# A change to a kernel

A Trainium2 kernel in raw Bass. Each change is traced through the code before it is run; then its result is given, and at the end why.

## The inputs

From the reference program:

~~~python
kernel_name = 'mk_decoder_postln_d2_seqx_r4_eb6af3'
~~~

The reference program's inputs, by name, type and shape:

~~~text
x: float32 [16, 256, 256]
ctx_1024: float32 [16, 256, 256]
mask_1x1xSxS2_ik0: int32 [1, 1, 256, 256]
L0_attn_ln1_g: float32 [256]
L0_attn_ln1_b: float32 [256]
L0_attn_ln2_g: float32 [256]
L0_attn_ln2_b: float32 [256]
L0_attn_tm_k: float32 [256]
L0_attn_tm_v: float32 [256]
L0_attn_tm_r: float32 [256]
L0_attn_time_decay: float32 [256]
L0_attn_time_first: float32 [256]
L0_attn_Wk: float32 [256, 256]
L0_attn_Wv: float32 [256, 256]
L0_attn_Wr: float32 [256, 256]
L0_attn_Wo: float32 [256, 256]
L0_attn_fm_k: float32 [256]
L0_attn_fm_r: float32 [256]
L0_attn_Fk: float32 [1024, 256]
L0_attn_Fr: float32 [256, 256]
L0_attn_Fv: float32 [256, 1024]
L0_xattn_w_q: float32 [256, 256]
L0_xattn_b_q: float32 [256]
L0_xattn_w_k: float32 [256, 256]
L0_xattn_b_k: float32 [256]
L0_xattn_w_v: float32 [256, 256]
L0_xattn_b_v: float32 [256]
L0_xattn_w_o: float32 [256, 256]
L0_xattn_b_o: float32 [256]
L0_ffn_router_w: float32 [7, 256]
L0_ffn_w_gate: float32 [7, 256, 1024]
L0_ffn_w_up: float32 [7, 256, 1024]
L0_ffn_w_down: float32 [7, 1024, 256]
L0_ffn_sw_gate: float32 [1, 256, 1024]
L0_ffn_sw_up: float32 [1, 256, 1024]
L0_ffn_sw_down: float32 [1, 1024, 256]
L1_attn_Wq: float32 [256, 256]
L1_attn_gq: float32 [256]
L1_attn_bq: float32 [256]
L1_attn_Wk: float32 [256, 256]
L1_attn_gk: float32 [256]
L1_attn_bk: float32 [256]
L1_attn_Wv: float32 [256, 256]
L1_attn_gv: float32 [256]
L1_attn_bv: float32 [256]
L1_attn_Wp: float32 [256, 256]
L1_attn_bp: float32 [256]
L1_xattn_Wq: float32 [256, 256]
L1_xattn_bq: float32 [256]
L1_xattn_Wk: float32 [256, 256]
L1_xattn_bk: float32 [256]
L1_xattn_Wv: float32 [256, 256]
L1_xattn_bv: float32 [256]
L1_xattn_Wo: float32 [256, 256]
L1_xattn_bo: float32 [256]
L1_ffn_gate_w: bfloat16 [32, 256]
L1_ffn_bias: float32 [32]
L1_ffn_W1: bfloat16 [32, 256, 128]
L1_ffn_W3: bfloat16 [32, 256, 128]
L1_ffn_W2: bfloat16 [32, 128, 256]
L1_ffn_sw1: bfloat16 [128, 256]
L1_ffn_sw3: bfloat16 [128, 256]
L1_ffn_sw2: bfloat16 [256, 128]
~~~

## The kernel

This version passes the check below. Parts that the changes do not touch are left out, as marked.

~~~python
from contextlib import ExitStack
import numpy as np
import concourse.bass as bass
from concourse import mybir
F32 = mybir.dt.float32
BF16 = mybir.dt.bfloat16
F32R = mybir.dt.float32r
I32 = mybir.dt.int32
U32 = mybir.dt.uint32
ALU = mybir.AluOpType
ACT = mybir.ActivationFunctionType
AX = mybir.AxisListType
P = 128
B, S, D = 16, 256, 256
N = B * S
KC = D // P
TB = S // P
U = 2
STEPS = B // U
NBLK = N // P
HEADS, DH = 16, 16
HPC = P // DH
QUADS = HEADS // 4
F = 1024
FC = F // P
E0, K0 = 7, 2
E0P = 8
# ... lines 28 to 37 stand in the diff
NEG = -1e30
EXP_MAX = 80.0
SCALE = 1.0 / DH ** 0.5
FAR = float(1 << 17)
DVE_STEPS = [25, 41]
# ... lines 43 to 48 left out
class Steps:
    def __init__(self, eng, sem, i, per):
        self.eng, self.sem, self.base, self.n, self.per = eng, sem, i * per, 0, per
    def mark(self, ins):
        self.n += 1
        ins.then_inc(self.sem, 1)
        return self.n
    def after(self, n):
        self.eng.wait_ge(self.sem, self.base + n)
    def do(self, ins):
        self.after(self.mark(ins))
    def close(self):
        assert self.n == self.per, (self.n, self.per)
class Store:
    def __init__(self):
        self.stage_sems = []
    def semaphore(self, nc, name):
        self.stage_sems.append(nc.alloc_semaphore(name=name))
        return self.stage_sems[-1]
# ... lines 68 to 76 left out
def seq(u, i):
    return U * i + u
# ... lines 79 to 83 left out
def setup_stage(nc, st, d):
    with ExitStack() as ctx:
        selrow = ctx.enter_context(nc.sbuf_tensor("setup_selrow", [P, HEADS, P], F32))
        loaded = st.semaphore(nc, "consts_loaded")
        zeroed = st.semaphore(nc, "consts_zeroed")
        shaped = st.semaphore(nc, "consts_shaped")
        padded = st.semaphore(nc, "slots_zeroed")
        decay = st.semaphore(nc, "decay_ready")
        block = ctx.enter_context(nc.Block())
        @block.sync
        def _(sp):
            sp.dma_start(st.vecs[:], d["vecs"]).then_inc(loaded, 16)
# ... lines 96 to 111 stand in the diff
            pool.memset(st.ident[:], 0.0).then_inc(zeroed, 1)
            pool.memset(st.lower[:], 1.0).then_inc(zeroed, 1)
            pool.memset(st.ones[:], 1.0).then_inc(zeroed, 1)
            pool.memset(st.hmask[:], 1.0).then_inc(zeroed, 1)
            pool.memset(selrow[:], 1.0).then_inc(zeroed, 1)
            pool.memset(st.eps[:], EPS).then_inc(zeroed, 1)
            pool.memset(st.blk[:], SCALE).then_inc(zeroed, 1)
            pool.memset(st.neghalf[:], -0.5).then_inc(zeroed, 1)
            pool.iota(st.iota[:], pattern=[[1, E1]], base=0, channel_multiplier=0,
                      allow_small_or_imprecise_dtypes=True).then_inc(zeroed, 1)
            pool.iota(st.base1[:], pattern=[[CAP1, E1]], base=0, channel_multiplier=0,
# ... lines 123 to 135 left out
            blk = st.blk[:].rearrange("p (h r) -> p h r", r=DH)
            pool.affine_select(out=blk, in_=blk, compare_op=ALU.is_ge, fill=0.0, base=0,
                               pattern=[[-DH, HPC], [0, DH]], channel_multiplier=1).then_inc(shaped, 1)
            pool.wait_ge(shaped, 6)
            pool.affine_select(out=blk, in_=blk, compare_op=ALU.is_ge, fill=0.0, base=DH - 1,
# ... lines 141 to 146 left out
        @block.scalar
        def _(act):
            act.wait_ge(loaded, 32)
            n = 2 * VECS.index("L0_attn_time_decay")
            act.activation(st.w[:], st.vecs[:, n:n + KC], ACT.Exp).then_inc(decay, 1)
        @block.vector
        def _(dve):
            dve.memset(st.macc0[:], 0.0).then_inc(decay, 1)
            dve.memset(st.macc1[:], 0.0).then_inc(decay, 1)
            dve.wait_ge(decay, 3)
            dve.wait_ge(zeroed, 11)
            dve.tensor_scalar(st.w[:], st.w[:], -1.0, None, ALU.mult).then_inc(decay, 1)
            dve.wait_ge(decay, 4)
def pool_rstd(pool, st, var, rstd, u, var_ready, rstd_ready, eps_added, count):
    pool.wait_ge(var_ready, count)
    pool.tensor_tensor(rstd[:, u, :], var[:, u, :, 1], st.eps[:, 0:TB], ALU.add).then_inc(eps_added, 1)
    pool.wait_ge(eps_added, count)
    pool.tensor_tensor(rstd[:, u, :], rstd[:, u, :], st.neghalf[:, 0:TB], ALU.pow).then_inc(rstd_ready, 1)
def dve_stats(dve, st, steps, x, stats, var, u, var_ready):
# ... lines 166 to 168 left out
    dve.sem_inc(st.dve_passed, 1)
    dve.bn_aggr(var[:, u, 0, :], stats[:, u, 0, :])
    dve.bn_aggr(var[:, u, 1, :], stats[:, u, 1, :]).then_inc(var_ready, 1)
# ... lines 172 to 176 left out
def rwkv_stage(nc, st, d):
    with ExitStack() as ctx:
        def sb(name, shape, dt=F32):
            return ctx.enter_context(nc.sbuf_tensor("rw_" + name, shape, dt))
        def sem(name):
            return st.semaphore(nc, "rw_" + name)
# ... lines 183 to 204 left out
        stats = [sb(f"stats{n}", [P, U, TB, 6]) for n in range(3)]
        var = [sb(f"var{n}", [P, U, TB, 2]) for n in range(3)]
        rstd = [sb(f"rstd{n}", [P, U, TB]) for n in range(3)]
# ... lines 208 to 211 left out
        x_loaded = [sem(f"x_loaded{u}") for u in range(U)]
        var_ready = [sem(f"var{n}_ready") for n in range(3)]
        rstd_ready = [sem(f"rstd{n}_ready") for n in range(3)]
        eps_added = [sem(f"eps{n}_added") for n in range(3)]
# ... lines 216 to 226 left out
        block = ctx.enter_context(nc.Block())
# ... lines 228 to 241 left out
        def _(sp):
            for u in range(U):
                sp.dma_start(x[:, u], xv[:, TB * u:TB * u + TB, :]).then_inc(x_loaded[u], 16)
            for t, n in ((wk, "L0_attn_Wk"), (wv, "L0_attn_Wv"), (wr, "L0_attn_Wr"), (wo, "L0_attn_Wo"),
                         (fk, "L0_attn_Fk"), (fr, "L0_attn_Fr"), (fv, "L0_attn_Fv")):
                sp.dma_start(t[:], col(d[n])).then_inc(w_loaded, 16)
            with sp.Fori(0, STEPS - 1) as i:
                for u in range(U):
                    sp.wait_ge(x_free, seq(u, i) + 1)
                    sp.dma_start(x[:, u], xv[:, bass.ds(TB * seq(u, i + 1), TB), :]).then_inc(x_loaded[u], 16)
        @block.gpsimd
        def _(pool):
            def rstd_of(u, i, n):
                pool_rstd(pool, st, var[n], rstd[n], u, var_ready[n], rstd_ready[n], eps_added[n], seq(u, i) + 1)
            def half(p, d, a, n):
                on(d, rstd_of, 1)
                on(n, rstd_of, 0)
                on(d, rstd_of, 2)
            all_halves(pool, half)
        @block.tensor
        def _(pe):
# ... lines 263 to 325 left out
        def _(act):
# ... lines 327 to 364 left out
        def _(dve):
# ... lines 366 to 372 left out
            def stats1(u, i, s):
                dve.wait_ge(x_loaded[u], 16 * i + 16)
                dve_stats(dve, st, s, x[:, u], stats[0], var[0], u, var_ready[0])
            def normal1(u, i):
                dve.wait_ge(rstd_ready[0], seq(u, i) + 1)
                dve_normalize(dve, nrm[:, u], x[:, u], var[0], rstd[0], u).then_inc(norm1, 1)
# ... lines 379 to 442 left out
            def normal2(u, i):
                dve.wait_ge(rstd_ready[1], seq(u, i) + 1)
                dve_normalize(dve, nrm[:, u], x2[:, u], var[1], rstd[1], u).then_inc(norm2, 1)
            def channel_blend(u, i, s):
# ... lines 447 to 449 left out
                dve.sem_inc(x_free, 1)
            def add_channel(u, i, s):
# ... lines 452 to 454 left out
                dve.sem_inc(kv_taken, 1)
# ... lines 456 to 458 left out
            def normal3(u, i):
                dve.wait_ge(rstd_ready[2], seq(u, i) + 1)
# ... lines 461 to 476 left out
            dve.sem_inc(kv_taken, 1)
            all_halves(dve, half)
            dve.wait_ge(x1_ready, B)
def xattn_stage(nc, st, d, layer):
# ... lines 481 to 488 left out
    with ExitStack() as ctx:
        def sb(name, shape, dt=F32):
            return ctx.enter_context(nc.sbuf_tensor(pre + name, shape, dt))
        def sem(name):
            return st.semaphore(nc, pre + name)
# ... lines 494 to 513 left out
        xn = sb("xn", [P, TB, D])
        stats = sb("stats", [P, U, TB, 6])
        var = sb("var", [P, U, TB, 2])
        rstd = sb("rstd", [P, U, TB])
# ... lines 518 to 530 left out
        dst = sb("dst", [P, U, TB, topk], U32)
        if masked:
            count, tiles, first = sb("count", [P, E0P]), sb("tiles", [P, E0P]), sb("first", [P, E0P])
# ... lines 534 to 538 left out
        ps = ctx.enter_context(nc.psum_tensor(pre + "ps", [P, U, 4, 512], F32))
# ... lines 540 to 555 left out
        varr, rstdr, epsr, xn_ready = sem("var_ready"), sem("rstd_ready"), sem("eps_added"), sem("xn_ready")
        rt_ready, rT_ready, lg_ready = sem("rt_ready"), sem("rT_ready"), sem("lg_ready")
        earg_ready, e_ready = sem("earg_ready"), sem("e_ready")
        hit_ready, pos_ready, dst_ready = sem("hit_ready"), sem("pos_ready"), sem("dst_ready")
        kept, xn_free = sem("kept"), sem("xn_free")
        sent = sem("rows_sent")
        stored = sem("rows_stored")
        a_steps, d_steps = sem("dve_query_steps"), sem("dve_output_steps")
# ... lines 564 to 570 stand in the diff
        def quad(q, u, j):
            return q[:, u, j // 2, 4 * (j % 2):4 * (j % 2) + 4]
        def all_halves(eng, half):
            half((0, 0), None, (1, 0))
            with eng.Fori(0, STEPS - 1) as i:
                half((1, i), (0, i), (0, i + 1))
                half((0, i + 1), (1, i), (1, i + 1))
            half((1, STEPS - 1), (0, STEPS - 1), None)
            half(None, (1, STEPS - 1), None)
        @block.sync
        def _(sp):
            for u in range(U):
                sp.dma_start(cx[:, u], ctx_v[:, :, S * u:S * u + S]).then_inc(cx_loaded[u], 16)
            for t, n in ((wq, wq_n), (wk, wk_n), (wv, wv_n), (wo, wo_n)):
                sp.dma_start(t[:], col(d[n])).then_inc(w_loaded, 16)
            sp.dma_start(rows[:], d["rows"][first_row:first_row + 2, :].partition_broadcast(P)).then_inc(w_loaded, 16)
            if masked:
                sp.dma_start(mi[:, 0], d["mask"].rearrange("(t p) k -> p t k", p=P)).then_inc(mask_loaded, 16)
                sp.dma_start(mi[:, 1], d["mask_t"].rearrange("(t p) k -> p t k", p=P)).then_inc(mask_loaded, 16)
                sp.wait_ge(preset, 3)
                sp.dma_start(wg[:, :, 0:experts], col(d["L0_ffn_router_w"])).then_inc(w_loaded, 16)
            else:
                sp.dma_start(wg_bf[:], col(d["L1_ffn_gate_w"])).then_inc(w_loaded, 16)
            def load(u, i):
                sp.wait_ge(qkv_ready, seq(u, i - 1) + 1)
                sp.dma_start(cx[:, u], ctx_v[:, :, bass.ds(S * seq(u, i), S)]).then_inc(cx_loaded[u], 16)
            def store(u, i):
                sp.wait_ge(xn_ready, seq(u, i) + 1)
                sp.dma_start(shared_v[:, bass.ds(TB * seq(u, i), TB), :], xn[:]).then_inc(stored, 16)
            with sp.Fori(1, STEPS) as i:
                for u in range(U):
                    load(u, i)
                    if not masked:
                        store(u, i - 1)
            if not masked:
                for u in range(U):
                    store(u, STEPS - 1)
        @block.gpsimd
        def _(pool):
            def rows_in(u, i):
                pool.tensor_copy(xin[:, u], st.res[:, bass.ds(TB * seq(u, i), TB), :]).then_inc(xin_ready, 1)
# ... lines 612 to 618 left out
            def normalized(u, i):
                pool.wait_ge(xn_ready, seq(u, i) + 1)
                pool.sem_inc(st.pool_passed, 1)
            def rows_out(u, i):
                here = bass.ds(TB * seq(u, i), TB)
                pool.tensor_copy(st.res[:, here, :], xn[:]).then_inc(kept, 1)
            def slots_out(u, i):
                here = bass.ds(TB * seq(u, i), TB)
                pool.wait_ge(dst_ready, seq(u, i) + 2)
                pool.sem_inc(st.pool_passed, 1)
# ... lines 629 to 632 left out
                else:
                    pool.tensor_copy(st.slot1[:, here, :], dst[:, u]).then_inc(kept, 1)
# ... lines 635 to 641 left out
            def slots_sent(u, i):
                if not masked:
                    pool.wait_ge(sent, 16 * TB * topk * (seq(u, i) + 1))
                    pool.wait_ge(stored, 16 * (seq(u, i) + 1))
                pool.wait_ge(kept, (4 if masked else 3) * (seq(u, i) + 1))
                pool.sem_inc(xn_free, 1)
            pool.sem_inc(xn_free, 1)
# ... lines 649 to 662 left out
        def _(pe):
# ... lines 664 to 751 left out
            def turn_rows(u, i):
                pe.wait_ge(xn_ready, seq(u, i) + 1)
                turn(bank(u, 2), xn).then_inc(rt_ready, 1)
# ... lines 755 to 810 left out
        def _(act):
# ... lines 812 to 876 left out
        def _(dve):
# ... lines 878 to 894 left out
            dve.sem_inc(dst_ready, 1)
# ... lines 896 to 901 left out
            def masked_queries(u, i):
# ... lines 903 to 911 left out
                dve.sem_inc(ql_ready, 1)
# ... lines 913 to 934 left out
            def normalize(u, i):
                dve.wait_ge(rstdr, seq(u, i) + 1)
                dve.wait_ge(xn_free, seq(u, i) + 1)
                dve_normalize(dve, xn, y[:, u], var, rstd, u).then_inc(xn_ready, 1)
            def choose(u, i, s):
# ... lines 940 to 950 left out
                dve.sem_inc(st.dve_passed, 1)
# ... lines 952 to 954 left out
                dve.sem_inc(st.dve_passed, 1)
# ... lines 956 to 1070 left out
def moe0_stage(nc, st, d):
    with ExitStack() as ctx:
        def sb(name, shape, dt=F32):
            return ctx.enter_context(nc.sbuf_tensor("m0_" + name, shape, dt))
        def sem(name):
            return st.semaphore(nc, "m0_" + name)
# ... lines 1077 to 1079 left out
        idx = sb("idx", [P, TB, K0], U32)
# ... lines 1081 to 1090 left out
        hi_ready, w_ready = sem("w_hi_ready"), sem("w_ready")
        padded, idx_ready, scattered = sem("slots_padded"), sem("idx_ready"), sem("rows_scattered")
        x_ready, t_ready, xh_ready, xl_ready = sem("x_ready"), sem("t_ready"), sem("xh_ready"), sem("xl_ready")
        gu_ready, silu_ready, h_ready = sem("gu_ready"), sem("silu_ready"), sem("h_ready")
        down_done, y_taken, y_stored = sem("down_done"), sem("y_taken"), sem("y_stored")
        steps = sem("dve_steps")
        block = ctx.enter_context(nc.Block())
# ... lines 1098 to 1116 left out
        def _(sp):
            def pad(row):
                sp.dma_start(rows(st.xs0, row), st.zero[:].unsqueeze(1).to_broadcast([P, TB, D])).then_inc(padded, 16)
            def pad_behind(e):
                pad(sp.value_load(st.end0[0:1, e:e + 1], min_val=0, max_val=TILES0_MAX * S))
            total = all_tiles(sp)
            for e in range(0, E0, 2):
                pad_behind(e)
            sp.wait_ge(padded, 16 * len(range(0, E0, 2)))
            for e in range(1, E0, 2):
                pad_behind(e)
            pad(total * S)
            sp.sem_inc(y_stored, 1)
            sp.wait_ge(t_ready, TILES_SHARED)
            sp.wait_ge(scattered, 16 * TB * K0 * TILES_SHARED)
            sp.dma_start(x[:], rows(st.xs0, 0)).then_inc(x_ready, 16)
            with sp.Fori(0, total) as j:
                sp.wait_ge(t_ready, TILES_SHARED + j + 1)
                sp.dma_start(x[:], rows(st.xs0, (j + 1) * S)).then_inc(x_ready, 16)
                sp.wait_ge(y_taken, TILES_SHARED + j + 2)
                sp.dma_start(rows(st.ys0, j * S), y[:]).then_inc(y_stored, 16)
            sp.wait_ge(y_stored, 16 * total + 1)
            sp.sem_inc(st.sp_passed, 1)
        @block.gpsimd
        def _(pool):
            def split(e, b, free):
                pool.wait_ge(down_done, free)
                pool.wait_ge(raw_loaded, 16 * 3 * (e + 1))
                pool.sem_inc(st.pool_passed, 1)
# ... lines 1146 to 1151 left out
            def split_lo(e, b, n):
                pool.wait_ge(hi_ready, 3 * e + n + 1)
                pool.tensor_tensor(w_lo[:, b, n], raw[:, n], w_hi[:, b, n].bitcast(F32), ALU.subtract).then_inc(w_ready, 1)
            def send(t):
                pool.tensor_copy(x[:], st.res[:, bass.ds(TB * t, TB), :]).then_inc(x_ready, 16)
                pool.tensor_copy(idx[:], st.slot0[:, bass.ds(TB * t, TB), :]).then_inc(idx_ready, 1)
                pool.wait_ge(idx_ready, t + 1)
                pool.wait_ge(x_ready, 16 * (t + 1))
                if isinstance(t, int) and t == 0:
                    pool.wait_ge(padded, 16 * (E0 + 1))
                pool.sem_inc(st.pool_passed, 1)
                for n in range(TB):
                    for j in range(K0):
                        pool.indirect_dma_start(
                            out=st.xs0, out_offset=bass.IndirectOffsetOnAxis(ap=idx[:, n, j:j + 1], axis=0),
                            in_=x[:, n, :], in_offset=None).then_inc(scattered, 16)
                pool.wait_ge(scattered, 16 * TB * K0 * (t + 1))
            def send_next(t):
                pool.wait_ge(t_ready, t)
                pool.sem_inc(st.pool_passed, 1)
# ... lines 1172 to 1189 left out
        def _(pe):
# ... lines 1191 to 1227 left out
            def expert(e, b, more):
                first, count = tiles_of(pe, e)
                pe.wait_ge(w_ready, 3 * (e + 1))
                pe.sem_inc(st.pe_passed, 1)
# ... lines 1232 to 1235 left out
        def _(act):
            load_raw(act, 0, shared_loaded)
            for n in range(3):
                act.wait_ge(shared_loaded[n], 16)
                act.activation(w_hi[:, 0, n], raw[:, n], ACT.Copy).then_inc(first_hi, 1)
            def part(t):
                act.wait_ge(t_ready, t + 1)
                act.activation(x_hi[:], xp[:], ACT.Copy).then_inc(xh_ready, 1)
            def tile(t):
                for m in range(FC):
                    act.wait_ge(gu_ready, FC * t + m + 1)
                    act.activation(sg[:, m % 4, :], gu[:, m % 4, 0, :], ACT.Silu).then_inc(silu_ready, 1)
                part(t + 1)
            part(0)
            act.wait_ge(first_lo, 3)
            load_raw(act, 1, 3 * [raw_loaded])
            with act.Fori(0, TILES_SHARED) as t:
                tile(t)
            def expert(e, b, more):
                first, count = tiles_of(act, e)
                if more:
                    act.wait_ge(w_ready, 3 * (e + 1))
                    act.sem_inc(st.act_passed, 1)
                    load_raw(act, e + 2, 3 * [raw_loaded])
                with act.Fori(0, count) as k:
                    tile(TILES_SHARED + first + k)
            over_experts(act, expert)
        @block.vector
        def _(dve):
            dve.sem_inc(y_taken, 1)
# ... lines 1266 to 1286 left out
            def expert(e, b, more):
                first, count = tiles_of(dve, e)
                with dve.Fori(0, count) as k:
                    hidden(TILES_SHARED + first + k)
                    dve.wait_ge(y_stored, 16 * (first + k) + 1)
                    dve.tensor_copy(y[:], yp[:, :, 0:D]).then_inc(y_taken, 1)
            over_experts(dve, expert)
def attn1_stage(nc, st, d):
    with ExitStack() as ctx:
        def sb(name, shape, dt=F32):
            return ctx.enter_context(nc.sbuf_tensor("a1_" + name, shape, dt))
        def sem(name):
            return st.semaphore(nc, "a1_" + name)
# ... lines 1300 to 1304 left out
        yr = sb("yr", [P, U, TB, K0, D])
        idx = sb("idx", [P, U, TB, K0], U32)
        xn = sb("xn", [P, U, TB, D])
# ... lines 1308 to 1316 left out
        stats = sb("stats", [P, U, TB, 6])
        var = sb("var", [P, U, TB, 2])
        rstd = sb("rstd", [P, U, TB])
# ... lines 1320 to 1323 left out
        yr_loaded = [sem(f"yr_loaded{u}") for u in range(U)]
        idx_ready, summed = sem("idx_ready"), sem("summed")
        varr, rstdr, epsr, xn_ready = sem("var_ready"), sem("rstd_ready"), sem("eps_added"), sem("xn_ready")
# ... lines 1327 to 1333 left out
        steps, steps2 = sem("dve_steps"), sem("dve_steps2")
        block = ctx.enter_context(nc.Block())
        @block.sync
        def _(sp):
            sp.dma_start(rows[:], d["rows"][len(ROWS) - 1:, :].partition_broadcast(P)).then_inc(w_loaded, 16)
            for t, n in zip(w + [wp], ("L1_attn_Wq", "L1_attn_Wk", "L1_attn_Wv", "L1_attn_Wp")):
                sp.dma_start(t[:], col(d[n])).then_inc(w_loaded, 16)
        @block.gpsimd
        def _(pool):
            def gather(i, u, start):
                pool.tensor_copy(idx[:, u], st.slot0[:, bass.ds(TB * U * i + TB * u, TB), :]).then_inc(idx_ready, 1)
                pool.wait_ge(idx_ready, start)
                pool.sem_inc(st.pool_passed, 1)
                for t in range(TB):
                    for j in range(K0):
                        pool.indirect_dma_start(
                            out=yr[:, u, t, j, :], out_offset=None, in_=st.ys0,
                            in_offset=bass.IndirectOffsetOnAxis(ap=idx[:, u, t, j:j + 1], axis=0)).then_inc(yr_loaded[u], 16)
            for u in range(U):
                gather(0, u, u + 1)
            with pool.Fori(0, STEPS - 1) as i:
                for u in range(U):
                    pool_rstd(pool, st, var, rstd, u, varr, rstdr, epsr, U * i + u + 1)
                for u in range(U):
                    pool.wait_ge(summed, U * i + u + 1)
                    pool.sem_inc(st.pool_passed, 1)
# ... lines 1360 to 1370 left out
        def _(pe):
# ... lines 1372 to 1377 left out
            with pe.Fori(0, STEPS) as i:
                for u in range(U):
                    pe.wait_ge(xn_ready, U * i + u + 1)
                    turn(bank(u, 0), xn[:, u]).then_inc(t_ready, 1)
# ... lines 1382 to 1390 left out
            pe.wait_ge(kept, B + 1)
# ... lines 1392 to 1419 left out
        def _(act):
            act.sem_inc(kept, 1)
            with act.Fori(0, STEPS) as i:
# ... lines 1423 to 1425 left out
                for u in range(U):
                    act.wait_ge(proj_ready, U * i + u + 1)
                    act.sem_inc(st.act_passed, 1)
# ... lines 1429 to 1432 left out
            act.wait_ge(kept, B + 1)
# ... lines 1434 to 1447 left out
        def _(dve):
            with dve.Fori(0, STEPS) as i:
                s = Steps(dve, steps, i, U * 7)
                for u in range(U):
                    blk = TB * U * i + TB * u
                    dve.wait_ge(yr_loaded[u], 16 * TB * K0 * (i + 1))
# ... lines 1454 to 1460 left out
                    dve.sem_inc(summed, 1)
                    dve_stats(dve, st, s, acc[:, u], stats, var, u, varr)
                for u in range(U):
                    dve.wait_ge(rstdr, U * i + u + 1)
                    s.mark(dve_normalize(dve, xn[:, u], acc[:, u], var, rstd, u))
                    s.after(s.n)
                    dve.sem_inc(st.dve_passed, 1)
                    dve.tensor_copy(st.res[:, bass.ds(TB * U * i + TB * u, TB), :], xn[:, u]).then_inc(xn_ready, 1)
                for u in range(U):
                    dve.wait_ge(kept, U * i + u + 2)
                    dve.sem_inc(st.dve_passed, 1)
# ... lines 1472 to 1476 left out
            dve.wait_ge(counted, B)
# ... lines 1478 to 1492 left out
            dve.sem_inc(out_ready, 1)
            with dve.Fori(0, STEPS) as i:
                s = Steps(dve, steps2, i, U * 4)
# ... lines 1496 to 1500 left out
                for u in range(U):
                    s.mark(dve.tensor_tensor(xn[:, u], st.res[:, bass.ds(TB * U * i + TB * u, TB), :],
                                             rows[:].to_broadcast([P, TB, D]), ALU.add))
                for u in range(U):
                    dve.wait_ge(vv_ready, U * i + u + 1)
                    dve.tensor_tensor(vvb[:, u], bank(u, 1)[:, :, 0:P],
                                      st.blk[:].unsqueeze(1).to_broadcast([P, KC, P]), ALU.mult).then_inc(vvb_ready, 1)
                for u in range(U):
                    dve.wait_ge(y_ready, U * i + u + 1)
                    s.after(s.n)
                    s.do(dve.tensor_tensor(xn[:, u], xn[:, u], bank(u, 3), ALU.add))
                    dve_stats(dve, st, s, xn[:, u], stats, var, u, var2)
                for u in range(U):
                    dve.wait_ge(rstd2, U * i + u + 1)
                    dve_normalize(dve, st.res[:, bass.ds(TB * U * i + TB * u, TB), :], xn[:, u], var, rstd,
# ... lines 1516 to 1522 stand in the diff
        def sem(name):
            return st.semaphore(nc, "m1_" + name)
        w1_all = sb("w1_all", [P, E1 + 1, KC, I1], BF16)
        w3_all = sb("w3_all", [P, E1 + 1, KC, I1], BF16)
        w2_all = sb("w2_all", [P, E1 + 1, D], BF16)
# ... lines 1528 to 1535 left out
        ps = ctx.enter_context(nc.psum_tensor("m1_ps", [P, U, 4, 512], F32))
        def bank(u, n):
            return ps[:, u, n, :].rearrange("p (a b) -> p a b", a=2)
        first_loaded, pair_loaded = sem("first_loaded"), sem("pair_loaded")
        w_ready, w2_ready = sem("w_ready"), sem("w2_ready")
        x_loaded, y_stored = [sem(f"x_loaded{u}") for u in range(U)], [sem(f"y_stored{u}") for u in range(U)]
# ... lines 1542 to 1548 stand in the diff
        def tile_rows(dram, t):
            return dram[bass.ds(S * t, S), :].rearrange("(n p) c -> p n c", p=P)
        @block.sync
        def _(sp):
            w1v = d["L1_ffn_W1"].rearrange("e (k p) n -> p e k n", p=P)
            w3v = d["L1_ffn_W3"].rearrange("e (k p) n -> p e k n", p=P)
            w2v = d["L1_ffn_W2"].rearrange("e p n -> p e n")
            def load_weights(e, n, loaded):
                for k in range(KC):
                    sp.dma_start(w1_all[:, bass.ds(e, n), k, :], w1v[:, bass.ds(e, n), k, :]).then_inc(loaded, 16)
                    sp.dma_start(w3_all[:, bass.ds(e, n), k, :], w3v[:, bass.ds(e, n), k, :]).then_inc(loaded, 16)
                sp.dma_start(w2_all[:, bass.ds(e, n), :], w2v[:, bass.ds(e, n), :]).then_inc(loaded, 16)
            def load_pair(i):
                sp.wait_ge(pair_loaded, 16 * LOADS * (i - EARLY) + 1)
                load_weights(U * i, U, pair_loaded)
            for u in range(U):
                sp.dma_start(x[:, u], tile_rows(st.xs1, u)).then_inc(x_loaded[u], 16)
                sp.sem_inc(y_stored[u], 1)
# ... lines 1567 to 1594 stand in the diff
                pool.tensor_copy(w1[:, u], w1_all[:, bass.ds(e, 1)].squeeze(1)).then_inc(w_ready, 1)
                pool.tensor_copy(w3[:, u], w3_all[:, bass.ds(e, 1)].squeeze(1)).then_inc(w_ready, 1)
            def used(i, u):
                pool.wait_ge(gu_ready, seq(u, i - 1) + 1)
                pool.sem_inc(st.pool_passed, 1)
            pool.wait_ge(first_loaded, 2 * 16 * LOADS)
            for u in range(U):
                widen(u, u)
            with pool.Fori(1, EARLY) as i:
                for u in range(U):
                    used(i, u)
                    widen(seq(u, i), u)
            with pool.Fori(EARLY, routed_pairs) as i:
                pool.wait_ge(pair_loaded, 16 * LOADS * (i - EARLY + 1) + 1)
# ... lines 1609 to 1618 stand in the diff
                pe.wait_ge(x_loaded[u], 16 * (i + 1))
                for t in range(TB):
                    for c in range(KC):
                        ins = pe.transpose(bank(u, 0)[:, c, t * P:t * P + P], x[:, u, t, c * P:c * P + P], st.ident[:])
                ins.then_inc(t_ready, 1)
            def gate_up(i, u):
                pe.wait_ge(xl_ready, seq(u, i) + 1)
                pe.wait_ge(w_ready, 2 * (seq(u, i) + 1))
# ... lines 1627 to 1644 left out
            with pe.Fori(0, pairs - 1) as i:
# ... lines 1646 to 1651 left out
            gate_up(pairs - 1, 1)
            for u in range(U):
                down(pairs - 1, u)
        @block.scalar
        def _(act):
            act.sem_inc(y_ready, U)
# ... lines 1658 to 1663 left out
            def output(i, u):
                act.wait_ge(down_done, seq(u, i) + 1)
                act.wait_ge(y_stored[u], 16 * i + 1)
                act.activation(y[:, u], bank(u, 2), ACT.Copy).then_inc(y_ready, 1)
            def widen_down(e, u):
                act.activation(w2[:, u], w2_all[:, bass.ds(e, 1)].squeeze(1), ACT.Copy).then_inc(w2_ready, 1)
# ... lines 1670 to 1684 left out
            with act.Fori(0, EARLY - 1) as i:
                step_pair(i, (seq(0, i + 1), seq(1, i + 1)))
            with act.Fori(EARLY - 1, routed_pairs - 1) as i:
                act.wait_ge(pair_loaded, 16 * LOADS * (i - EARLY + 2) + 1)
                step_pair(i, (seq(0, i + 1), seq(1, i + 1)))
            with act.Fori(routed_pairs - 1, pairs - 1) as i:
                step_pair(i, (E1, E1))
# ... lines 1692 to 1697 stand in the diff
                dve.wait_ge(xh_ready, seq(u, i) + 1)
                dve.tensor_tensor(x_lo[:, u], bank(u, 0), x_hi[:, u].bitcast(F32), ALU.subtract).then_inc(xl_ready, 1)
            def hidden(i, u):
                s = Steps(dve, steps, seq(u, i), 2)
                dve.wait_ge(silu_ready, seq(u, i) + 1)
                s.do(dve.tensor_tensor(h[:, u, :], sg[:, u, :], bank(u, 1)[:, 1, :], ALU.mult))
                s.do(dve.tensor_copy(h_hi[:, u, :], h[:, u, :]))
                dve.tensor_tensor(h_lo[:, u, :], h[:, u, :], h_hi[:, u, :].bitcast(F32), ALU.subtract).then_inc(h_ready, 1)
                s.close()
            for u in range(U):
                low(0, u)
            hidden(0, 0)
            with dve.Fori(0, pairs - 1) as i:
                low(i + 1, 0)
                hidden(i, 1)
# ... lines 1713 to 1784 stand in the diff
                    for j in range(K1):
                        for t in range(TB):
                            n_sum = s.mark(dve.scalar_tensor_tensor(sh[:, u, t, :], yr[:, u, t, j, :],
                                                                    st.gate1[:, bass.ds(blk + t, 1), j:j + 1].squeeze(1),
                                                                    sh[:, u, t, :], ALU.mult, ALU.add))
# ... lines 1790 to 1796 stand in the diff
def xattn0_stage(nc, st, d):
# ... lines 1798 to 1804 stand in the diff
        def sb(name, shape, dt=F32):
            return ctx.enter_context(nc.sbuf_tensor(name, shape, dt))
        def dram(name, shape):
            return nc.dram_tensor(name, shape, F32, kind="Internal").ap()
        st.res = sb("res", [P, NBLK, D])
        st.vecs = sb("vecs", [P, KC * len(VECS)])
        st.ebias = sb("ebias", [P, E1])
        st.zero = sb("zero", [P, D])
        st.ident = sb("ident", [P, P])
        st.identb = sb("identb", [P, P], BF16)
        st.lower = sb("lower", [P, P], BF16)
        st.ones = sb("ones", [P, P], BF16)
        st.hmask = sb("hmask", [P, HPC])
        st.selrow = sb("selrow", [P, HEADS, P], F32R)
        st.eps = sb("eps", [P, 8])
        st.dve_passed = ctx.enter_context(nc.semaphore("dve_passed"))
        st.act_passed = ctx.enter_context(nc.semaphore("act_passed"))
        st.sp_passed = ctx.enter_context(nc.semaphore("sp_passed"))
        st.pe_passed = ctx.enter_context(nc.semaphore("pe_passed"))
        st.pool_passed = ctx.enter_context(nc.semaphore("pool_passed"))
        st.consts_ready = ctx.enter_context(nc.semaphore("consts_ready"))
        st.blk = sb("blk", [P, P])
        st.neghalf = sb("neghalf", [P, 8])
        st.iota = sb("iota", [P, E1])
        st.base1 = sb("base1", [P, E1])
        st.w = sb("w", [P, KC])
        st.macc0 = sb("macc0", [P, U, E0P], BF16)
        st.macc1 = sb("macc1", [P, U, E1], BF16)
        st.slot0 = sb("slot0", [P, NBLK, K0], U32)
        st.gate0 = sb("gate0", [P, NBLK, K0])
        st.slot1 = sb("slot1", [P, NBLK, K1], U32)
        st.gate1 = sb("gate1", [P, NBLK, K1])
        st.expert0 = sb("expert0", [P, NBLK, K0])
        st.rank0 = sb("rank0", [P, NBLK, K0])
        st.tile0 = sb("tile0", [P, E0P], I32)
# ... lines 1840 to 1850 stand in the diff
      "L1_xattn_Wq", "L1_xattn_Wk", "L1_xattn_Wv", "L1_ffn_gate_w", "L0_xattn_w_o", "L1_xattn_Wo"]
def kernel(**inputs):
    import numpy as _np
    import concourse.bacc as _bacc
    from concourse import mybir as _mybir
# ... lines 1856 to 1858 left out
    arrays["x"] = a["x"].reshape(N, D)
    arrays["ctx"] = _np.ascontiguousarray(a["ctx_1024"].reshape(N, D).T)
# ... lines 1861 to 1872 left out
    d = {n: nc.dram_tensor("in_" + n, v.shape, _mybir.dt.from_np(v.dtype), kind="ExternalInput").ap()
         for n, v in arrays.items()}
    out = nc.dram_tensor("out", (N, D), F32, kind="ExternalOutput").ap()
    decoder(nc, d, out)
    r = _run(nc, [{"in_" + n: v for n, v in arrays.items()}], core_ids=[0])
    return r.results[0]["out"].reshape(B, S, D)
~~~

## The check

Each version is built for the chip and then run in the instruction-level simulator with its race detector on. The run must end, and the outputs must be finite and agree with the reference within bounds. A version can fail by a data race, a semaphore race, a deadlock, NaN or inf, wrong values, a read of memory that it has not written, or a refusal by the build. The simulator fills memory that was never written with NaN and refuses most reads of bytes that still belong to an earlier tile.

## Change 1, to the kernel above

~~~diff
--- before.py
+++ after.py
@@ -28,10 +28,9 @@
 TILES_SHARED = N // S
 E1, K1, I1 = 32, 4, 128
 CAP1 = 2 * (2 * 512) * K1 // E1
-SHARED1 = E1 * CAP1
-DUMP1 = SHARED1 + N
-ROWS1 = DUMP1 + S
-TILES1 = (SHARED1 + N) // S
+SLOTS1 = E1 * CAP1
+DUMP1 = SLOTS1
+TILES1 = (SLOTS1 + N) // S
 TILES0_MIN = N * K0 // S
 TILES0_MAX = TILES0_MIN + E0
 EPS = 1e-5
@@ -96,16 +95,16 @@
             sp.dma_start(st.ebias[:], d["L1_ffn_bias"].partition_broadcast(P)).then_inc(loaded, 16)
             sp.wait_ge(loaded, 32)
             sp.wait_ge(zeroed, 1)
-            for r in range(0, SHARED1, 8 * P):
-                n = min(8 * P, SHARED1 - r)
+            for r in range(0, SLOTS1, 8 * P):
+                n = min(8 * P, SLOTS1 - r)
                 sp.dma_start(st.xs1[r:r + n, :].rearrange("(n p) c -> p n c", p=P),
                              st.zero[:].unsqueeze(1).to_broadcast([P, n // P, D])).then_inc(padded, 16)
-            sp.dma_start(st.ys1[DUMP1:ROWS1, :].rearrange("(n p) c -> p n c", p=P),
+            sp.dma_start(st.ys1[DUMP1:DUMP1 + S, :].rearrange("(n p) c -> p n c", p=P),
                          st.zero[:].unsqueeze(1).to_broadcast([P, TB, D])).then_inc(padded, 16)
             first, n = TILES0_MIN * S, E0 * TB
             sp.dma_start(st.ys0[first:first + E0 * S, :].rearrange("(n p) c -> p n c", p=P),
                          st.zero[:].unsqueeze(1).to_broadcast([P, n, D])).then_inc(padded, 16)
-            sp.wait_ge(padded, 16 * (-(-SHARED1 // (8 * P)) + 2))
+            sp.wait_ge(padded, 16 * (-(-SLOTS1 // (8 * P)) + 2))
         @block.gpsimd
         def _(pool):
             pool.memset(st.zero[:], 0.0).then_inc(zeroed, 1)
@@ -564,7 +563,7 @@
         counted, tiles_ready = sem("counted"), sem("tiles_ready")
         block = ctx.enter_context(nc.Block())
         ctx_v = d["ctx"].rearrange("(k p) n -> p k n", p=P)
-        shared_v = st.xs1[SHARED1:SHARED1 + N, :].rearrange("(n p) c -> p n c", p=P)
+        shared_v = st.xsh.rearrange("(n p) c -> p n c", p=P)
         GROUPS = QUADS * TB
         def group(u, t):
             return ps[:, u, 2 * t:2 * t + 2].rearrange("p k (a b) -> p (k a) b", a=2)
@@ -1516,7 +1515,8 @@
                                   u).then_inc(out_ready, 1)
                 s.close()
             dve.wait_ge(out_ready, B + 1)
-def moe1_stage(nc, st, d):
+def moe1_stage(nc, st, d, out):
+    W, ROUNDS = 4, B // 4
     with ExitStack() as ctx:
         def sb(name, shape, dt=F32):
             return ctx.enter_context(nc.sbuf_tensor("m1_" + name, shape, dt))
@@ -1542,7 +1542,20 @@
         t_ready, xh_ready, xl_ready, gu_ready = sem("t_ready"), sem("xh_ready"), sem("xl_ready"), sem("gu_ready")
         silu_ready, h_ready, down_done, y_ready = sem("silu_ready"), sem("h_ready"), sem("down_done"), sem("y_ready")
         steps = sem("dve_steps")
+        sh = sb("sh", [P, W, TB, D])
+        yr = sb("yr", [P, W, TB, K1, D])
+        idx = sb("idx", [P, W, TB, K1], U32)
+        xn = sb("xn", [P, W, TB, D])
+        stats = sb("stats", [P, W, TB, 6])
+        var = sb("var", [P, W, TB, 2])
+        rstd = sb("rstd", [P, W, TB])
+        sh_loaded, yr_loaded = [sem(f"sh_loaded{u}") for u in range(W)], [sem(f"yr_loaded{u}") for u in range(W)]
+        stored = [sem(f"stored{u}") for u in range(W)]
+        idx_ready, summed, out_steps = sem("idx_ready"), sem("summed"), sem("dve_out_steps")
+        varr, rstdr, epsr, xn_ready = sem("var_ready"), sem("rstd_ready"), sem("eps_added"), sem("xn_ready")
         block = ctx.enter_context(nc.Block())
+        sh_v = st.ysh.rearrange("(n p) c -> p n c", p=P)
+        out_v = out.rearrange("(n p) c -> p n c", p=P)
         pairs, routed_pairs = TILES1 // U, E1 // U
         EARLY = 4
         LOADS = 2 * KC + 1
@@ -1567,28 +1580,50 @@
             load_weights(0, U * EARLY, first_loaded)
             load_weights(E1, 1, first_loaded)
             sp.sem_inc(pair_loaded, 1)
-            def load(i, u):
+            def load(i, u, tile):
                 sp.wait_ge(t_ready, seq(u, i - 1) + 1)
-                sp.dma_start(x[:, u], tile_rows(st.xs1, seq(u, i))).then_inc(x_loaded[u], 16)
-            def store(i, u):
+                sp.dma_start(x[:, u], tile).then_inc(x_loaded[u], 16)
+            def load_routed(i, u):
+                load(i, u, tile_rows(st.xs1, seq(u, i)))
+            def load_shared(i, u):
+                load(i, u, tile_rows(st.xsh, seq(u, i - routed_pairs)))
+            def store(i, u, tile):
                 sp.wait_ge(y_ready, seq(u, i) + U + 1)
-                sp.dma_start(tile_rows(st.ys1, seq(u, i)), y[:, u]).then_inc(y_stored[u], 16)
+                sp.dma_start(tile, y[:, u]).then_inc(y_stored[u], 16)
+            def store_routed(i, u):
+                store(i, u, tile_rows(st.ys1, seq(u, i)))
+            def store_shared(i, u):
+                store(i, u, tile_rows(st.ysh, seq(u, i - routed_pairs)))
             for u in range(U):
-                load(1, u)
+                load_routed(1, u)
             with sp.Fori(0, routed_pairs - EARLY) as i:
                 load_pair(i + EARLY)
                 for u in range(U):
-                    load(i + 2, u)
-                    store(i, u)
-            with sp.Fori(routed_pairs - EARLY, pairs - 2) as i:
-                for u in range(U):
-                    load(i + 2, u)
-                    store(i, u)
+                    load_routed(i + 2, u)
+                    store_routed(i, u)
+            with sp.Fori(routed_pairs - EARLY, routed_pairs - 2) as i:
+                for u in range(U):
+                    load_routed(i + 2, u)
+                    store_routed(i, u)
+            with sp.Fori(routed_pairs - 2, routed_pairs) as i:
+                for u in range(U):
+                    load_shared(i + 2, u)
+                    store_routed(i, u)
+            with sp.Fori(routed_pairs, pairs - 2) as i:
+                for u in range(U):
+                    load_shared(i + 2, u)
+                    store_shared(i, u)
             for i in (pairs - 2, pairs - 1):
                 for u in range(U):
-                    store(i, u)
+                    store_shared(i, u)
             for u in range(U):
                 sp.wait_ge(y_stored[u], 16 * pairs + 1)
+            for u in range(W):
+                sp.dma_start(sh[:, u], sh_v[:, TB * u:TB * u + TB, :]).then_inc(sh_loaded[u], 16)
+            with sp.Fori(0, ROUNDS - 1) as i:
+                for u in range(W):
+                    sp.wait_ge(xn_ready, W * i + u + 1)
+                    sp.dma_start(sh[:, u], sh_v[:, bass.ds(TB * (W * (i + 1) + u), TB), :]).then_inc(sh_loaded[u], 16)
         @block.gpsimd
         def _(pool):
             def widen(e, u):
@@ -1609,10 +1644,31 @@
                 for u in range(U):
                     used(i, u)
                     widen(seq(u, i), u)
-            with pool.Fori(routed_pairs, pairs) as i:
-                for u in range(U):
-                    used(i, u)
-                    widen(E1, u)
+            for u in range(U):
+                used(routed_pairs, u)
+                widen(E1, u)
+            pool.sem_inc(w_ready, 2 * U * (pairs - routed_pairs - 1))
+            for u in range(U):
+                pool.wait_ge(y_stored[u], 16 * routed_pairs + 1)
+            def gather(i, u, count):
+                pool.tensor_copy(idx[:, u], st.slot1[:, bass.ds(TB * (W * i + u), TB), :]).then_inc(idx_ready, 1)
+                pool.wait_ge(idx_ready, count)
+                pool.sem_inc(st.pool_passed, 1)
+                for t in range(TB):
+                    for j in range(K1):
+                        pool.indirect_dma_start(
+                            out=yr[:, u, t, j, :], out_offset=None, in_=st.ys1,
+                            in_offset=bass.IndirectOffsetOnAxis(ap=idx[:, u, t, j:j + 1], axis=0)).then_inc(yr_loaded[u], 16)
+            for u in range(W):
+                gather(0, u, u + 1)
+            with pool.Fori(0, ROUNDS - 1) as i:
+                for u in range(W):
+                    pool_rstd(pool, st, var, rstd, u, varr, rstdr, epsr, W * i + u + 1)
+                    pool.wait_ge(summed, W * i + u + 1)
+                    pool.sem_inc(st.pool_passed, 1)
+                    gather(i + 1, u, W * (i + 1) + u + 1)
+            for u in range(W):
+                pool_rstd(pool, st, var, rstd, u, varr, rstdr, epsr, W * (ROUNDS - 1) + u + 1)
         @block.tensor
         def _(pe):
             def turn(i, u):
@@ -1692,6 +1748,14 @@
             gate(pairs - 1, 1)
             for u in range(U):
                 output(pairs - 1, u)
+            for u in range(W):
+                act.sem_inc(stored[u], 1)
+            with act.Fori(0, ROUNDS) as i:
+                for u in range(W):
+                    act.wait_ge(xn_ready, W * i + u + 1)
+                    act.dma_start(out_v[:, bass.ds(TB * (W * i + u), TB), :], xn[:, u]).then_inc(stored[u], 16)
+            for u in range(W):
+                act.wait_ge(stored[u], 16 * ROUNDS + 1)
         @block.vector
         def _(dve):
             def low(i, u):
@@ -1713,72 +1777,10 @@
                 low(i + 1, 1)
                 hidden(i + 1, 0)
             hidden(pairs - 1, 1)
-def output_stage(nc, st, d, out):
-    U, STEPS = 4, B // 4
-    with ExitStack() as ctx:
-        def sb(name, shape, dt=F32):
-            return ctx.enter_context(nc.sbuf_tensor("out_" + name, shape, dt))
-        def sem(name):
-            return st.semaphore(nc, "out_" + name)
-        sh = sb("sh", [P, U, TB, D])
-        yr = sb("yr", [P, U, TB, K1, D])
-        idx = sb("idx", [P, U, TB, K1], U32)
-        xn = sb("xn", [P, U, TB, D])
-        stats = sb("stats", [P, U, TB, 6])
-        var = sb("var", [P, U, TB, 2])
-        rstd = sb("rstd", [P, U, TB])
-        sh_loaded, yr_loaded = [sem(f"sh_loaded{u}") for u in range(U)], [sem(f"yr_loaded{u}") for u in range(U)]
-        stored = [sem(f"stored{u}") for u in range(U)]
-        idx_ready, summed, steps = sem("idx_ready"), sem("summed"), sem("dve_steps")
-        varr, rstdr, epsr, xn_ready = sem("var_ready"), sem("rstd_ready"), sem("eps_added"), sem("xn_ready")
-        block = ctx.enter_context(nc.Block())
-        sh_v = st.ys1[SHARED1:SHARED1 + N, :].rearrange("(n p) c -> p n c", p=P)
-        out_v = out.rearrange("(n p) c -> p n c", p=P)
-        @block.sync
-        def _(sp):
-            for u in range(U):
-                sp.dma_start(sh[:, u], sh_v[:, TB * u:TB * u + TB, :]).then_inc(sh_loaded[u], 16)
-            with sp.Fori(0, STEPS - 1) as i:
-                for u in range(U):
-                    sp.wait_ge(xn_ready, U * i + u + 1)
-                    sp.dma_start(sh[:, u], sh_v[:, bass.ds(TB * U * (i + 1) + TB * u, TB), :]).then_inc(sh_loaded[u], 16)
-        @block.scalar
-        def _(act):
-            for u in range(U):
-                act.sem_inc(stored[u], 1)
-            with act.Fori(0, STEPS) as i:
-                for u in range(U):
-                    act.wait_ge(xn_ready, U * i + u + 1)
-                    act.dma_start(out_v[:, bass.ds(TB * U * i + TB * u, TB), :], xn[:, u]).then_inc(stored[u], 16)
-            for u in range(U):
-                act.wait_ge(stored[u], 16 * STEPS + 1)
-        @block.gpsimd
-        def _(pool):
-            def gather(i, u, count):
-                pool.tensor_copy(idx[:, u], st.slot1[:, bass.ds(TB * U * i + TB * u, TB), :]).then_inc(idx_ready, 1)
-                pool.wait_ge(idx_ready, count)
-                pool.sem_inc(st.pool_passed, 1)
-                for t in range(TB):
-                    for j in range(K1):
-                        pool.indirect_dma_start(
-                            out=yr[:, u, t, j, :], out_offset=None, in_=st.ys1,
-                            in_offset=bass.IndirectOffsetOnAxis(ap=idx[:, u, t, j:j + 1], axis=0)).then_inc(yr_loaded[u], 16)
-            for u in range(U):
-                gather(0, u, u + 1)
-            with pool.Fori(0, STEPS - 1) as i:
-                for u in range(U):
-                    pool_rstd(pool, st, var, rstd, u, varr, rstdr, epsr, U * i + u + 1)
-                    pool.wait_ge(summed, U * i + u + 1)
-                    pool.sem_inc(st.pool_passed, 1)
-                    gather(i + 1, u, U * (i + 1) + u + 1)
-            for u in range(U):
-                pool_rstd(pool, st, var, rstd, u, varr, rstdr, epsr, U * (STEPS - 1) + u + 1)
-        @block.vector
-        def _(dve):
-            with dve.Fori(0, STEPS) as i:
-                s = Steps(dve, steps, i, U * (3 + TB * K1))
-                for u in range(U):
-                    blk = TB * U * i + TB * u
+            with dve.Fori(0, ROUNDS) as i:
+                s = Steps(dve, out_steps, i, W * (3 + TB * K1))
+                for u in range(W):
+                    blk = TB * (W * i + u)
                     dve.wait_ge(sh_loaded[u], 16 * (i + 1))
                     s.do(dve.tensor_tensor(sh[:, u], sh[:, u], st.res[:, bass.ds(blk, TB), :], ALU.add))
                     dve.wait_ge(yr_loaded[u], 16 * TB * K1 * (i + 1))
@@ -1790,7 +1792,7 @@
                         s.after(n_sum)
                     dve.sem_inc(summed, 1)
                     dve_stats(dve, st, s, sh[:, u], stats, var, u, varr)
-                    dve.wait_ge(rstdr, U * i + u + 1)
+                    dve.wait_ge(rstdr, W * i + u + 1)
                     dve.wait_ge(stored[u], 16 * i + 1)
                     dve_normalize(dve, xn[:, u], sh[:, u], var, rstd, u).then_inc(xn_ready, 1)
                 s.close()
@@ -1798,7 +1800,7 @@
     xattn_stage(nc, st, d, 0)
 def xattn1_stage(nc, st, d):
     xattn_stage(nc, st, d, 1)
-STAGES = [setup_stage, rwkv_stage, xattn0_stage, moe0_stage, attn1_stage, xattn1_stage, moe1_stage]
+STAGES = [setup_stage, rwkv_stage, xattn0_stage, moe0_stage, attn1_stage, xattn1_stage]
 def decoder(nc, d, out):
     st = Store()
     with ExitStack() as ctx:
@@ -1840,11 +1842,12 @@
         st.tiles0 = sb("tiles0", [P, E0], I32)
         st.end0 = sb("end0", [P, E0], I32)
         st.xs0, st.ys0 = dram("xs0", [(TILES0_MAX + 1) * S, D]), dram("ys0", [TILES0_MAX * S, D])
-        st.xs1, st.ys1 = dram("xs1", [ROWS1, D]), dram("ys1", [ROWS1, D])
+        st.xs1, st.ys1 = dram("xs1", [SLOTS1, D]), dram("ys1", [SLOTS1 + S, D])
+        st.xsh, st.ysh = dram("xsh", [N, D]), dram("ysh", [N, D])
         for stage in STAGES:
             stage(nc, st, d)
             st.end_stage(nc)
-        output_stage(nc, st, d, out)
+        moe1_stage(nc, st, d, out)
 _T = ["L0_attn_Wk", "L0_attn_Wv", "L0_attn_Wr", "L0_attn_Wo", "L0_attn_Fk", "L0_attn_Fr", "L0_attn_Fv",
       "L0_xattn_w_q", "L0_xattn_w_k", "L0_xattn_w_v", "L0_ffn_router_w",
       "L1_attn_Wq", "L1_attn_Wk", "L1_attn_Wv", "L1_attn_Wp",
~~~

### Trace

1. Hunks in diff order.
   - Constants: `SHARED1` and `ROWS1` go; `SLOTS1 = E1 * CAP1`, `DUMP1 = SLOTS1`.
   - Setup: zeroing of `xs1` and of the dump rows of `ys1` is renamed.
   - xattn: `shared_v` now views `st.xsh`.
   - moe1 head: new argument `out`, `W, ROUNDS = 4, 4`, new buffers `sh, yr, idx, xn, stats, var, rstd` and their semaphores.
   - moe1 SP: loads and stores split into routed and shared; `sh` loads appended.
   - moe1 Pool: the shared widening loop becomes one pair plus `pool.sem_inc(w_ready, ...)`; gathers and rstd appended.
   - moe1 ACT and DVE: output store and sum loops appended; `output_stage` removed.
   - Driver: `STAGES` shortened, `xs1 [SLOTS1]`, `ys1 [SLOTS1 + S]`, new `xsh, ysh [N, D]`.

2. Sizes. `CAP1 = 2*1024*4//32 = 256`, so `SLOTS1 = 8192` and `TILES1 = 12288//256 = 48`, giving `pairs = 24`, `routed_pairs = 16`. Setup zeroes 8 blocks of 1024 rows of `xs1`, plus two others, and the wait is 16*(8+2). The counts agree. `ys1` rows 8192 to 8447 are zeroed and a gather of `DUMP1 = 8192` is in bounds.

3. Can a scatter into `xs1` run past row 8191? There are 4096*4 = 16384 choices for 8192 slots, so some must be dropped. Formerly `xs1` had dump rows and now it has none. The scatter and any bounds argument are in the omitted lines 635 to 641, which cannot be guessed. An open risk, not a finding.

4. `xsh` writer: `store(u, i)` on xattn's SP covers `bass.ds(TB * seq(u, i), TB)` for seq 0 to 15, which is all 32 blocks. The stage ends before moe1 reads it, and `slots_sent` already waits `stored`.

5. SP loops. `load_routed(1)`; `Fori(0, 12)` loads pairs 2 to 13 and stores 0 to 11; `Fori(12, 14)` loads 14, 15 and stores 12, 13; `Fori(14, 16)` loads shared pairs 16, 17, tiles 0 to 3 of `xsh`, and stores 14, 15; `Fori(16, 22)` loads up to pair 23, tile 15, and stores 16 to 21. The static tail stores 22 and 23, tiles 12 to 15 of `ysh`. Every tile appears once.

6. May Pool gather from `ys1` too early? It waits `pool.wait_ge(y_stored[u], 16 * routed_pairs + 1)`, that is 257. The start is 1 and each store adds 16. Store i needs `y_ready`, whose activation waited `y_stored[u]` at 16*i+1, so only one store per `u` is in flight. The value 257 means store 15 has landed in full. Later stores go to `ysh`, a separate tensor.

7. SP's `sh` loads follow `sp.wait_ge(y_stored[u], 16 * pairs + 1)` for both u, so all of `ysh` is written. Reloads wait `xn_ready` at W*i+u+1, after DVE's last read of `sh[:, u]`.

8. Appended gather loop. `idx[:, u]` and `yr[:, u]` are rewritten after `summed` at W*i+u+1; DVE raises it after `s.after(n_sum)` and after waiting `yr_loaded[u]` at 128*(i+1). The eight DMAs per u give 128 per round. ACT's `stored[u]` starts at 1 and DVE waits 16*i+1 before writing `xn[:, u]`. All four rounds hold, and Pool's last `pool_rstd` group covers round 3.

9. Space: the new buffers take 8192 + 32768 + 8192 bytes per partition and little else. The weights in `w*_all` take about 50688 and the printed persistent tensors about 50 KB. The sum is well short of 208 KiB.

10. `w_ready` arithmetic. PE waits `pe.wait_ge(w_ready, 2 * (seq(u, i) + 1))`. Routed widening gives 32*2 = 64. The E1 pair gives 4 more, so 68. `pool.sem_inc(w_ready, 2 * U * (pairs - routed_pairs - 1))` adds 2*2*7 = 28, so 96, and the last wait is 2*48 = 96. No deadlock by count.

11. Is the 28 ordered after the E1 copies? The Pool stream is: `used(16, 0)`, two `tensor_copy` into `w1[:, 0]` and `w3[:, 0]`, `used(16, 1)`, two into `w1[:, 1]` and `w3[:, 1]`, then the bare `sem_inc`. The copies raise `w_ready` on completion. No wait on `w_ready` stands before the `sem_inc`. The Trainium skill's page "PSUM — Partial Sum Buffer" states that a semaphore operation is a sequencer instruction, which waits only for earlier instructions to be dispatched, not to complete. So the 28 may land while a copy is in flight.

12. Consequence with numbers. `used(16, 1)` requires `gu_ready` at 32, the end of PE's `gate_up(15, 1)`; that says nothing of the copies into slot 1. With slot 0 done, the value is 66; the early 28 lifts it to 94. PE's `gate_up(16, 1)` waits 68 and may pass while `w1[:, 1]` and `w3[:, 1]` are being written. If slot 0's copies are also unfinished, the value is 64 + 28 = 92 and `gate_up(16, 0)`, waiting 66, may pass too. The two waits can be met by the copies or by the bare increment.

13. Is there any closing line? PE also waits `xl_ready`, raised by DVE after the transposed input; it does not depend on Pool. Elsewhere the bare increments either come first (`act.sem_inc(y_ready, U)`) or follow an explicit completion wait, as `s.after(n_sum)` before `dve.sem_inc(summed, 1)`. This one has neither. Whether the simulator lets this increment overtake the copies is not shown.

14. Removed block: the loop over pairs 16 to 23 held `used` waits protecting `w1, w3`. Since the weights no longer change after pair 16, those waits are not needed. The old stage boundary ordered `ys1`; step 6 replaces it.

15. Weighing. The dataflow of the merged tail is well ordered. The one visible hole is the bare `sem_inc` on `w_ready`, whose target waits 66 and 68 can be met by two unordered sources; reading half-written weights would follow from it. A scatter out of `xs1` is the second, unseen risk. The forecast is a semaphore race on `w_ready`, with a substantial chance that the check orders the increment behind the copies and the version passes.

Verdict before the run: it fails with a semaphore race (chance of passing: 43 in 100).

### Result

The version failed with a semaphore race.

~~~text
SemaphoreRace: PE (I-10750) waits for semaphore $108 m1_w_ready >= 66, which can be met by Pool (I-10348) (incremented it to 65), Pool (I-10349) (incremented it to 66) and also by Pool (I-10354) (incremented it to 96): on hardware the wait may pass after either.
~~~

## Trying a fix

Steps 11 to 13 found this fault. Pool's I-10348 and I-10349 are the slot 0 copies reaching 65 and 66; I-10354 is the unordered bare increment, shown at 96. A repair must make it follow all four E1 copies, so Pool must first wait for 68.

~~~diff
--- before.py
+++ after.py
@@ -1648,4 +1648,5 @@
                 used(routed_pairs, u)
                 widen(E1, u)
+            pool.wait_ge(w_ready, 2 * U * (routed_pairs + 1))
             pool.sem_inc(w_ready, 2 * U * (pairs - routed_pairs - 1))
             for u in range(U):
~~~

The wait asks for 4 * 17 = 68, which only the 64 routed and four E1 copies supply, so the added 28 follows every increment that PE's waits for 66 and 68 count. The total stays 96, and Pool waits only on its own earlier copies, so no deadlock arises. No space is added. The remaining risk is a fault hidden by the first, likely in the left-out scatter into the shortened `xs1`. Chance of passing: 87 in 100.

The patched version passed the check.

The run confirms that waiting for 68 before adding 28 passes the check, though the patched version was not run on a chip. The patch cures the fault. It keeps the merged tail; Pool now waits for its last shared copies before it goes on. The "must" in the text before the patch is too strict: adding the 28 only after PE has passed its waits for 66 and 68 would be safe as well (not run), because an increment that a wait did not count is also safe when it is ordered after that wait.

## Why change 1 failed

The deciding rule is on the Trainium skill's PSUM page: a semaphore operation is a sequencer instruction that waits only for earlier instructions to be dispatched, while an increment attached to an engine instruction fires on completion. An increment that a wait did not count, but that can meet the wait in place of one that it counted, races with it when it is ordered neither after the wait nor after the increments that the wait counted; the bare 28 was ordered after neither for PE's wait for 66.

Before the change, every printed `w_ready` increment in `moe1_stage` sat on a `tensor_copy`, so none could run ahead. By that page a chip could be harmed: PE could start on shared weights still being copied (not run).

The trace in hindsight. The forecast was right, and by the real cause. Step 11 decided it, and steps 10 and 12 supplied arithmetic that recounts. Step 13's survey of bare increments elsewhere cannot be complete, because lines are left out. Its doubt whether the simulator lets the increment overtake the copies did not matter: in that run the increment came after all four copies, at 68 + 28 = 96, and the checker still objected, because no order required it. Step 3's doubt about a scatter past row 8191 rested on left-out lines; the patched version keeps that allocation and passed, which closes it for this check only. The space estimate in step 9 leaves out the stage's unprinted buffers, which proved harmless.

To carry over. When a bare increment is put behind increments that engine instructions make on the same semaphore, check every wait that does not count it but that it could meet in place of an increment that the wait counts: the bare increment has to be ordered after that wait or after the increments that the wait counts. Program order behind the engine instructions does not give that order; a wait for their completion does.
